# A change to a kernel

A Trainium2 kernel in raw Bass. Each change is traced through the code before it is run; then its result is given, and at the end why.

## The inputs

From the reference program:

~~~python
kernel_name = 'mk_lm_tower_d1_tok_ids1024_r4_69df43'
~~~

The reference program's inputs, by name, type and shape:

~~~text
x: int32 [32, 512]
L0_tok_W: float32 [256, 50257]
L0_attn_Win_f: float32 [1024, 256]
L0_attn_convw_f: float32 [512, 4]
L0_attn_convb_f: float32 [512]
L0_attn_Wx_f: float32 [80, 512]
L0_attn_Wdt_f: float32 [512, 16]
L0_attn_bdt_f: float32 [512]
L0_attn_Alog_f: float32 [512, 32]
L0_attn_Dp_f: float32 [512]
L0_attn_Wout_f: float32 [256, 512]
L0_attn_ln_g_f: float32 [256]
L0_attn_ln_b_f: float32 [256]
L0_attn_Win_b: float32 [1024, 256]
L0_attn_convw_b: float32 [512, 4]
L0_attn_convb_b: float32 [512]
L0_attn_Wx_b: float32 [80, 512]
L0_attn_Wdt_b: float32 [512, 16]
L0_attn_bdt_b: float32 [512]
L0_attn_Alog_b: float32 [512, 32]
L0_attn_Dp_b: float32 [512]
L0_attn_Wout_b: float32 [256, 512]
L0_attn_ln_g_b: float32 [256]
L0_attn_ln_b_b: float32 [256]
L0_attn_Wfuse: float32 [256, 512]
L0_attn_bfuse: float32 [256]
L0_ffn_ln1_weight: float32 [256]
L0_ffn_ln1_bias: float32 [256]
L0_ffn_ln2_weight: float32 [256]
L0_ffn_ln2_bias: float32 [256]
L0_ffn_qkv_weight: float32 [384, 256]
L0_ffn_proj_weight: float32 [256, 256]
L0_ffn_router_weight: float32 [256, 8]
L0_ffn_moe_w1: float32 [8, 256, 512]
L0_ffn_moe_w2: float32 [8, 512, 256]
~~~

## The kernel

This version passes the check below. Parts that the changes do not touch are left out, as marked.

~~~python
import numpy as np
from contextlib import ExitStack
import concourse.bass as bass
from concourse import mybir
F32 = mybir.dt.float32
F32R = mybir.dt.float32r
BF16 = mybir.dt.bfloat16
I32 = mybir.dt.int32
U32 = mybir.dt.uint32
ALU = mybir.AluOpType
ACT = mybir.ActivationFunctionType
AX_X = mybir.AxisListType.X
P = 128
# ... lines 14 to 19 left out
RK = 16
NX = 2 * NS + RK
DT_ROWS = (2 * NS, 3 * NS)
NXR = DT_ROWS[1] + RK
TAPS = 4
SEQ = 512
# ... lines 26 to 34 left out
def mamba_stage(nc, tok_ids, table, w, h1_dram):
    ctx = ExitStack()
    with ctx:
        def sb(name, shape, dt=F32):
            return ctx.enter_context(nc.sbuf_tensor(name, shape, dt))
        def sem(name):
            return ctx.enter_context(nc.semaphore(name))
# ... lines 42 to 60 left out
        ident = sb("ident", [P, P])
# ... lines 62 to 105 left out
        names = """c_tab cv xl_ok ld_win0 ld_win1 ld_w0 ld_w1 ld_ids prep_a win_ok split
# ... lines 107 to 109 left out
          fl_ok s_ps o_ps fo_ok sq_ok ss_ps rv_ok rr_ok f_ps fin_ok h1_st acc gt2 e_bc e_da e_tp e_h e_hc e_y""".split()
        S = {n: sem("m_" + n) for n in names}
# ... lines 112 to 122 left out
        def weights(eng, d):
# ... lines 124 to 133 left out
            for dst, name in ((convb, "convb"), (bdt, "bdt"), (dp, "Dp"), (lng, "ln_g")):
                eng.dma_start(dst[d][:], k[name]).then_inc(done, 16)
# ... lines 136 to 141 left out
        def _(sp):
# ... lines 143 to 151 left out
            def store_residual(s):
                sp.wait_ge(S["h0_ok"], s + 1)
                dst = h1_dram[bass.ds(s * SEQ, SEQ), :].rearrange("(j p) c -> p j c", p=P)
                sp.dma_start(dst, h0c[:, bass.ds(s % 2, 1)].squeeze(1)).then_inc(S["h1_st"], 16)
# ... lines 156 to 192 left out
        def _(pool):
# ... lines 194 to 199 left out
            pool.memset(ident[:], 0.0).then_inc(S["c_tab"], 1)
            pool.wait_ge(S["c_tab"], 4)
            pool.affine_select(out=ident[:], in_=ident[:], compare_op=ALU.not_equal, fill=1.0, base=0,
                               pattern=[[-1, P]], channel_multiplier=1).then_inc(S["c_tab"], 1)
            pool.wait_ge(S["c_tab"], 5)
            pool.affine_select(out=smask0[:], in_=ones[0:NS, :], compare_op=ALU.is_gt, fill=0.0, base=0,
# ... lines 206 to 234 left out
            def keep_residual(s):
# ... lines 236 to 239 left out
                pool.tensor_tensor(h0c[:, bass.ds(s % 2, 1)].squeeze(1), g[:],
                                   cvec[:].unsqueeze(1).to_broadcast([P, TT, DM]), ALU.add).then_inc(S["h0_ok"], 1)
            def add_rows(t, d, s):
# ... lines 243 to 247 left out
                dst = h1_dram[bass.ds(s * SEQ, SEQ), :].rearrange("(j p) c -> p j c", p=P)
                pool.dma_start(dst, fb[d][:], accum_op=ALU.add).then_inc(S["acc"], 16)
# ... lines 250 to 286 left out
        def _(act):
            weights(act, 1)
            def scan_weights():
# ... lines 290 to 295 left out
                for d in range(DIRS):
                    act.activation(amat[d][:], amat[d][:], ACT.Copy, scale=-1.0).then_inc(S["prep_a"], 1)
                act.wait_ge(S["prep_a"], 3 * DIRS)
            def row_var(t):
# ... lines 300 to 302 left out
                act.activation(r2[:], pss[:, 0:TT], ACT.Identity, bias=eps[:], scale=1.0 / DM).then_inc(S["rv_ok"], 1)
            def ln_apply(s):
# ... lines 305 to 307 left out
                for j in range(TT):
                    act.activation(xn[:, j, :], g[:, j, :], ACT.Identity, bias=shift[:, j:j + 1],
                                   scale=rstd[:, j:j + 1]).then_inc(S["xn_ok"], 1)
            def xt_copy(s):
                for k in range(KD):
                    act.wait_ge(S["xt_ps"], KD * s + k + 1)
                    act.activation(xt[0][:, k, :], pj[k][:], ACT.Copy).then_inc(S["xt_ok"], 1)
            def last_tap_and_bias(t, d, tiles):
                tap = TAPS - 1
                for m in tiles:
# ... lines 318 to 321 left out
                    act.activation(uc[d][:, m, :], pj[m][:], ACT.Identity, bias=convb[d][:, m:m + 1],
                                   scale=convw[d][:, m, tap:tap + 1]).then_inc(S["a_ok"], 1)
# ... lines 324 to 333 left out
            def xd_copy(t, d):
# ... lines 335 to 337 left out
                act.activation(xd[d][0:NXR, :], px[0:NXR, :], ACT.Copy).then_inc(S["xd_ok"], 1)
# ... lines 339 to 351 left out
            def softplus_exp(t, halves=range(NP)):
                for h in halves:
                    mm = slice(2 * h, 2 * h + 2)
# ... lines 355 to 357 left out
                    act.activation(y[:, mm, :], lg[:, mm, :], ACT.Exp, scale=-1.0).then_inc(S["y_ok"], 1)
            def softplus_sum(t, halves=range(NP)):
                for h in halves:
                    mm = slice(2 * h, 2 * h + 2)
# ... lines 362 to 364 left out
                    act.activation(wk[:, mm, :], y[:, mm, :], ACT.Identity, bias=1.0).then_inc(S["w_ok"], 1)
            def softplus_log(t, halves=range(NP)):
                for h in halves:
                    mm = slice(2 * h, 2 * h + 2)
                    act.wait_ge(S["w_ok"], NP * t + h + 1)
                    act.activation(lg[:, mm, :], wk[:, mm, :], ACT.Ln).then_inc(S["l_ok"], 1)
            def decays(t, d):
                for m in range(MD):
                    act.wait_ge(S["dt_ok"], t + 1)
                    act.activation(y[:, m, :], v[:, m, :], ACT.Exp, scale=amat[d][:, m, 0:1]).then_inc(S["da_ok"], 1)
            def project_copies(t):
                for k in range(KD):
# ... lines 377 to 380 left out
                    act.activation(fo[:, k, :], po[k][:], ACT.Copy).then_inc(S["fo_ok"], 1)
            def finish(t, d):
# ... lines 383 to 385 left out
                for j in range(TT):
                    act.wait_ge(S["f_ps"], 2 * t + j // 2 + 1)
                    act.activation(fb[d][:, j, :], po[j // 2][:, (j % 2) * DM:(j % 2 + 1) * DM], ACT.Copy,
                                   scale=r3[:, j:j + 1]).then_inc(S["fin_ok"], 1)
            def more_states(t, d):
                wait_apart(act, S["fl_ok"], 3 * t + 3)
                go = act.value_load(live[0:1, d:d + 1], min_val=0, max_val=1)
                with act.If(go > 0):
                    with act.Fori(1, NS) as n:
                        c = act.snap(act_count)
                        for m in range(MD):
                            act.wait_ge(S["e_h"], c * MD + m + 1)
                            act.wait_ge(S["h_ok"], MD * t + m + 1)
                            act.activation(y[:, m, :], v[:, m, :], ACT.Exp, scale=amat[d][:, m, bass.ds(n, 1)]
# ... lines 400 to 461 left out
        def _(pe):
            mm = nc.tensor.matmul
            pe.wait_ge(S["c_tab"], 5)
            def fused_bias():
                weights_in(pe)
                pe.wait_ge(S["rows_ok"], 1)
                for d in range(DIRS):
                    for k in range(KD):
                        mm(po[0][:, 0:DM], fo[:, 0, (d * KD + k) * P:(d * KD + k + 1) * P], wfus[d][:, k, :],
                           start=(d == 0 and k == 0), stop=False)
                mm(po[0][:, 0:DM], ones[0:1, :], bfus[:], start=False, stop=True).then_inc(S["ct_ok"], 1)
            def turn_x(s):
                pe.wait_ge(S["xn_ok"], TT * (s + 1))
                for k in range(KD):
                    if not (isinstance(s, int) and s == 0):
                        pe.wait_ge(S["vc_ok"], MD * (2 * s - 1) + k + 1)
                    for j in range(TT):
                        i = nc.tensor.transpose(pj[k][:, j * P:(j + 1) * P], xn[:, j, k * P:(k + 1) * P], ident[:])
                    i.then_inc(S["xt_ps"], 1)
            def in_proj(t, d, half, tiles):
                ps = ("u_ps", "z_ps")[half]
                for m in tiles:
# ... lines 484 to 489 left out
                    for k in range(KD):
                        for n, (wp, xp) in enumerate(PARTS):
                            i = mm(pj[m][:], win[d][wp][:, k, c:c + P], xt[xp][:, k, :],
                                   start=(k == 0 and n == 0), stop=(k == KD - 1 and n == 2))
                    i.then_inc(S[ps], 1)
            def x_dbl(t, d):
                if not (isinstance(t, int) and t == 0):
                    pe.wait_ge(S["fl_ok"], 3 * t)
                for m in range(MD):
                    pe.wait_ge(S["uc_ok"], MD * t + m + 1)
                    i = mm(px[0:NXR, :], wx[d][:, m, :], uc[d][:, m, :], start=(m == 0), stop=(m == MD - 1))
                i.then_inc(S["xd_ps"], 1)
            def dt_proj(t, d):
                pe.wait_ge(S["xd_ok"], t + 1)
                for m in range(MD):
                    pe.wait_ge(S["z_ok"], MD * t + m + 1)
                    rows = slice(DT_ROWS[m % 2], DT_ROWS[m % 2] + RK)
                    mm(pj[m][:], wdt[d][rows, m * P:(m + 1) * P], xd[d][rows, :], start=True, stop=True
                       ).then_inc(S["dt_ps"], 1)
            def dead_sums(t, d):
                pe.wait_ge(S["xm_ok"], t + 1)
                for m in range(MD):
                    i = mm(px[:, m:m + 1], wdta[d][2 * NS:NX, m * P:(m + 1) * P], xmax[2 * NS:NX, :],
                           start=True, stop=True)
                i.then_inc(S["qd_ps"], 1)
            def dead_count(t):
                pe.wait_ge(S["gt_ok"], 2 * t + 2)
                mm(px[:, 8:8 + MD], ones[:], dgt[:], start=True, stop=True).then_inc(S["cnt_ps"], 1)
            def state_sum(t):
# ... lines 519 to 523 left out
                mm(pss[:], smask0[:], bcp[:], start=True, stop=True).then_inc(S["s_ps"], 1)
            def out_proj(t, d):
                for k in range(KD):
                    if k == 0 and not (isinstance(t, int) and t == 0):
                        pe.wait_ge(S["fin_ok"], TT * t)
                    for m in range(MD):
                        pe.wait_ge(S["yz_ok"], NP * t + m // 2 + 1)
                        i = mm(po[k][:], wout[d][:, m, k * P:(k + 1) * P], yz[:, m, :],
                               start=(m == 0), stop=(m == MD - 1))
                    i.then_inc(S["o_ps"], 1)
            def row_squares(t, last=False):
# ... lines 535 to 537 left out
                for j in range(TT):
                    for k in range(KD):
                        i = mm(pss[:, j:j + 1], sq[:, k, j * P:(j + 1) * P], ones[:, 0:1],
                               start=(k == 0), stop=(k == KD - 1))
                i.then_inc(S["ss_ps"], 1)
            def fusion(t, d):
                pe.wait_ge(S["fo_ok"], KD * (t + 1))
                for h in range(2):
                    for jj in range(2):
                        j = 2 * h + jj
                        for k in range(KD):
                            i = mm(po[h][:, jj * DM:(jj + 1) * DM], fo[:, k, j * P:(j + 1) * P], wfus[d][:, k, :],
# ... lines 550 to 588 left out
        def _(dve):
# ... lines 590 to 639 left out
            def conv(t, d):
                for pair, n in ((0, 0), (0, 1), (0, 2), (1, 0), (1, 1), (1, 2)):
                    tap = TAPS - 2 - n
                    late, early = slice(n + 1, SEQ), slice(0, SEQ - n - 1)
                    to, of = (late, early) if d == 0 else (early, late)
                    for m in (2 * pair, 2 * pair + 1):
                        if n == 0:
                            dve.wait_ge(S["a_ok"], MD * t + m + 1)
                        else:
                            dve.wait_ge(S["cv"], PAD * MD * t + 6 * pair + 2 * (n - 1) + m % 2 + 1)
                        stt(uc[d][:, m, to], pj[m][:, of], convw[d][:, m, tap:tap + 1], uc[d][:, m, to],
                            ALU.mult, ALU.add).then_inc(S["cv"], 1)
            def bc_product(t, d):
                dve.wait_ge(S["xd_ok"], t + 1)
                if not (isinstance(t, int) and t == 0):
                    dve.wait_ge(S["s_ps"], t)
# ... lines 656 to 672 left out
            def pairs():
                return [(h, slice(2 * h, 2 * h + 2)) for h in range(NP)]
            def over_pair(row):
                return row.unsqueeze(1).to_broadcast([P, 2, SEQ])
            def softplus(t):
                for h, mm in pairs():
                    dve.wait_ge(S["w_ok"], NP * t + h + 1)
                    dve.wait_ge(S["l_ok"], NP * t + h + 1)
                    stt(wk[:, mm, :], wk[:, mm, :], 1.0, lg[:, mm, :], ALU.subtract, ALU.subtract
                        ).then_inc(S["g_ok"], 1)
                    dve.wait_ge(S["g_ok"], NP * t + h + 1)
                    tt(wk[:, mm, :], y[:, mm, :], wk[:, mm, :], ALU.subtract).then_inc(S["d0_ok"], 1)
# ... lines 685 to 687 left out
            def scan(t, d):
                step = slice(None) if d == 0 else slice(None, None, -1)
# ... lines 690 to 694 left out
            def dead_part(t, d):
                dve.wait_ge(S["s_ps"], t + 1)
                dve.wait_ge(S["fl_ok"], 3 * t + 2)
                for h, mm in pairs():
                    stt(qq[:, mm, :], over_pair(pss[:]), dall[:], v[:, mm, :], ALU.mult, ALU.mult
# ... lines 700 to 704 left out
            def outputs(t, d):
                dve.wait_ge(S["h_ok"], MD * (t + 1))
                tt(tp[:], tp[:], bb[d][:, 1, :].unsqueeze(1).to_broadcast([P, MD, SEQ]), ALU.mult
                   ).then_inc(S["hc_ok"], 1)
            def more_states(t, d):
                wait_apart(dve, S["fl_ok"], 3 * t + 3)
                go = dve.value_load(live[0:1, d:d + 1], min_val=0, max_val=1)
                step = slice(None) if d == 0 else slice(None, None, -1)
# ... lines 713 to 735 left out
            def sums(t):
                for h, mm in pairs():
                    dve.wait_ge(S["hc_ok"], t + 1)
                    dve.wait_ge(S["q2_ok"], MD * t + 2 * h + 2)
                    tt(tp[:, mm, :], tp[:, mm, :], qq[:, mm, :], ALU.add).then_inc(S["yv_ok"], 1)
            def gate(t, d):
# ... lines 742 to 744 left out
                for h, mm in pairs():
                    dve.wait_ge(S["yv_ok"], NP * t + h + 1)
                    tt(yz[:, mm, :], tp[:, mm, :], zs[d][:, mm, :], ALU.mult).then_inc(S["yz_ok"], 1)
# ... lines 748 to 753 left out
            bias_rows()
            xt_low(0)
            conv(0, 0)
            split_win(1)
            bc_product(0, 0)
            out_weights()
            dead_test(0, 0)
            dead_mask(0, 0)
            softplus(0)
            softplus_end(0)
            def slots(s):
                for d in range(DIRS):
                    t = 2 * s + d
                    conv(t + 1, 1 - d)
                    if d == 0:
                        ln_stats(s + 1)
                    dead_part(t, d)
                    scan(t, d)
                    bc_product(t + 1, 1 - d)
                    outputs(t, d)
                    more_states(t, d)
                    if d == 0:
                        xt_low(s + 1)
                    sums(t)
                    gate(t, d)
                    dead_test(t + 1, 1 - d)
                    softplus(t + 1)
                    dead_mask(t + 1, 1 - d)
                    softplus_end(t + 1)
            slots(0)
            with dve.Fori(1, NSEQ) as s:
                slots(s)
NCH = 32
BB = 16
NG = 4
NQ = 4
# ... lines 790 to 796 stand in the diff
V_BANK = (2, 3)
GD = NG * HD
TOP = 2
PAIR = 512
RING = 4
X_ROWS = NSEQ * SEQ + PAIR
XW = DM + 4
TOKEN, FIRST, AHEAD, SECOND = DM, DM + 1, DM + 2, DM + 3
PICKS = 14
ROUTES = 27
TABLES = 11 + NQ + 2 + 2 * NE + NQ
NT = NSEQ * SEQ // P
MASKED = -2.0 ** 127
def attention_stage(nc, w, h1_dram, out, xd_dram, both_all):
    ctx = ExitStack()
    with ctx:
        def sb(name, shape, dt=F32):
            return ctx.enter_context(nc.sbuf_tensor(name, shape, dt))
        wq = sb("a_wq", [P, KD, QT, P])
        wp = sb("a_wp", [P, 2, DM])
        wr = sb("a_wr", [P, KD, NE])
# ... lines 818 to 824 stand in the diff
        h1 = [sb(f"a_h1{i}", [P, TT, DM]) for i in range(RING)]
        stats = sb("a_stats", [P, TT, 6])
        mv = sb("a_mv", [P, TT, 2])
        ve = sb("a_ve", [P, 2, TT])
        rs1 = sb("a_rs1", [P, 2, TT])
        mean = sb("a_mean", [P, NCH * TT])
# ... lines 831 to 838 stand in the diff
        mx = sb("a_mx", [P, BB, NG])
        sm = sb("a_sm", [P, BB, NG])
        rs = sb("a_rs", [P, BB, NG])
        pt = sb("a_pt", [P, BB, P])
        ao = sb("a_ao", [P, 2, SEQ])
        fi = sb("a_fi", [P, TT, DM])
        hh = sb("a_hh", [P, TT, DM])
        bs = sb("a_bs", [P, TT, DM])
        st2 = sb("a_st2", [P, TT, 6])
        mv2 = sb("a_mv2", [P, TT, 2])
        ve2 = sb("a_ve2", [P, TT])
        rr2 = sb("a_rr2", [P, TT])
        x2t = sb("a_x2t", [P, KD, SEQ])
        lgc = sb("a_lgc", [P, TT, NE])
        expert = sb("a_expert", [P, NE])
        seen = sb("a_seen", [P, NE])
        ones = sb("a_ones", [P, P], BF16)
        before = sb("a_before", [P, P], BF16)
        top = sb("a_top", [P, TOP, TT])
        pick = [sb(f"a_pick{k}", [P, TT]) for k in range(TOP)]
        gap = sb("a_gap", [P, TT])
        odds = sb("a_odds", [P, TT])
        whole = sb("a_whole", [P, TT])
        first = sb("a_first", [P, TT])
        token = sb("a_token", [P, TT])
        flag = sb("a_flag", [P, TT, NE])
        rest = sb("a_rest", [P, TT, NE])
        hot = [sb(f"a_hot{k}", [P, TT, NE]) for k in range(TOP)]
        both = sb("a_both", [P, TT, NE], BF16)
        row = sb("a_row", [P, TT, NE])
        hrow = [sb(f"a_hrow{k}", [P, TT, NE]) for k in range(TOP)]
        dest = sb("a_dest", [P, TOP, TT])
        idx = sb("a_idx", [P, TOP, TT], I32)
        xs = [sb(f"a_xs{i}", [P, TT, XW]) for i in range(2)]
        A = [ctx.enter_context(nc.psum_tensor(f"a_pa{i}", [P, SEQ], F32)) for i in range(4)]
        B = [ctx.enter_context(nc.psum_tensor(f"a_pb{i}", [P, SEQ], F32)) for i in range(4)]
        names = """c0 ld_w ld_h0 ld_h1 ld_h2 ld_h3 st1 rq1 core_ok t1_ps lt_ok qk_ps qk_ok v_ps v_ok s_ps mx_ok
          sub_ok ex_ok su_ok rc_ok p_ok pt_ps pt_ok av_ps ao_ok pr_ps fi_ok hh_ok bs_ok st2 ve2 rr2 x2_ok t2_ps x2t_ok
          lg_ps lg_ok st_b rt rk_ps od_ok scat""".split()
        S = {n: ctx.enter_context(nc.semaphore("a_" + n)) for n in names}
        block = ctx.enter_context(nc.Block())
        def wait_apart(eng, *waits):
            waits = [(s, v if isinstance(v, int) else eng.to_reg(v)) for s, v in waits]
            eng.wait_ge(S["c0"], 1)
# ... lines 883 to 891 left out
        def _(sp):
            for dst, name in ((wq, "wq"), (wr, "wr")):
                src = w[name].rearrange("(k p) j e -> p k j e", p=P) if name == "wq" else \
                    w[name].rearrange("(k p) e -> p k e", p=P)
                sp.dma_start(dst[:], src).then_inc(S["ld_w"], 16)
# ... lines 897 to 899 left out
            def load(c):
                for j in range(TT):
                    sp.dma_start(h1[c % RING][:, j, :], h1_v[bass.ds(c * BB + 4 * j, 4), :, :]
                                 ).then_inc(S[f"ld_h{c % RING}"], 16)
            def results(c):
                for j in range(TT):
                    sp.dma_start(out_v[bass.ds(c * BB + 4 * j, 4), :, :], bs[:, j, :]).then_inc(S["st_b"], 16)
            def slot(c):
                if c > 0:
                    sp.wait_ge(S["bs_ok"], c)
                if c > 2:
                    sp.wait_ge(S["scat"], 16 * TT * TOP * (c - 2))
                if c + RING - 1 < NCH:
                    load(c + RING - 1)
                if c > 0:
                    results(c - 1)
            for c in range(RING - 1):
                load(c)
            for c in range(NCH + 1):
                slot(c)
            sp.wait_ge(S["st_b"], 16 * TT * NCH)
            for i in range(RING):
                sp.wait_ge(S[f"ld_h{i}"], 16 * TT * (NCH // RING))
        @block.gpsimd
        def _(pool):
            pool.memset(nh[:], -0.5).then_inc(S["c0"], 1)
            pool.wait_ge(S["c0"], 1)
            done = 1
            for tile, value in ((ident, 0.0), (cmask, 0.0), (vmask, 0.0), (gmask, 1.0)):
                pool.memset(tile[:], value).then_inc(S["c0"], 1)
                done += 1
                pool.wait_ge(S["c0"], done)
            pool.affine_select(out=gmask[:], in_=gmask[:], compare_op=ALU.is_ge, fill=0.0, base=0,
                               pattern=[[-HD, NG]], channel_multiplier=1).then_inc(S["c0"], 1)
            pool.wait_ge(S["c0"], done + 1)
            pool.affine_select(out=gmask[:], in_=gmask[:], compare_op=ALU.is_ge, fill=0.0, base=HD - 1,
                               pattern=[[HD, NG]], channel_multiplier=-1).then_inc(S["c0"], 1)
            pool.wait_ge(S["c0"], done + 2)
            done += 2
            pool.affine_select(out=ident[:], in_=ident[:], compare_op=ALU.not_equal, fill=1.0, base=0,
# ... lines 940 to 952 stand in the diff
                pool.memset(vmask[S_A * q:S_A * (q + 1), HD * q:HD * (q + 1)], 1.0).then_inc(S["c0"], 1)
                done += 1
                pool.wait_ge(S["c0"], done)
            pool.memset(ones[:], 1.0).then_inc(S["c0"], 1)
            pool.wait_ge(S["c0"], done + 1)
            pool.affine_select(out=before[:], in_=ones[:], compare_op=ALU.is_gt, fill=0.0, base=0,
                               pattern=[[1, P]], channel_multiplier=-1).then_inc(S["c0"], 1)
            pool.wait_ge(S["c0"], done + 2)
            done += 2
            for e in range(NE):
                pool.memset(expert[:, e:e + 1], float(e)).then_inc(S["c0"], 1)
                pool.wait_ge(S["c0"], done + 1)
                pool.memset(seen[:, e:e + 1], float(e * X_ROWS)).then_inc(S["c0"], 1)
                pool.wait_ge(S["c0"], done + 2)
                done += 2
            for q in range(NQ):
                pool.iota(token[S_A * q:S_A * (q + 1), :], [[4, TT]], base=q - BB, channel_multiplier=SEQ,
                          allow_small_or_imprecise_dtypes=True).then_inc(S["c0"], 1)
                pool.wait_ge(S["c0"], done + 1)
                done += 1
            assert done == TABLES
            def scales1(c):
                wait_apart(pool, (S["st1"], 2 * c + 2), (S["core_ok"], TT * c))
                pool.tensor_scalar(ve[:, 0, :], mv[:, :, 1], 1.0, EPS, ALU.mult, ALU.add).then_inc(S["rq1"], 1)
                pool.tensor_scalar(ve[:, 1, :], mv[:, :, 1], 1.0 + EPS, EPS * EPS, ALU.mult, ALU.add
                                   ).then_inc(S["rq1"], 1)
                pool.wait_ge(S["rq1"], 3 * c + 2)
                pool.tensor_tensor(rs1[:], ve[:], nh[:].unsqueeze(1).to_broadcast([P, 2, TT]), ALU.pow
                                   ).then_inc(S["rq1"], 1)
            def scales2(c):
                wait_apart(pool, (S["st2"], 2 * c + 2), (S["x2_ok"], TT * c))
                pool.tensor_scalar(ve2[:], mv2[:, :, 1], 1.0, EPS, ALU.mult, ALU.add).then_inc(S["ve2"], 1)
                pool.wait_ge(S["ve2"], c + 1)
                pool.tensor_tensor(rr2[:], ve2[:], nh[:], ALU.pow).then_inc(S["rr2"], 1)
            def per_row(tile, i):
                return tile[:, 4 * i:4 * i + 4, :].unsqueeze(3).to_broadcast([P, 4, NG, S_A])
            def normalise(c):
                for n, i in enumerate(BANKS):
# ... lines 991 to 993 left out
            def base(c):
# ... lines 995 to 997 left out
            def send(c, p):
                wait_apart(pool, (S["rt"], ROUTES * (c + 1)))
                for j in range(TT):
                    for k in range(TOP):
                        pool.indirect_dma_start(out=xd_dram, out_offset=bass.IndirectOffsetOnAxis(
                            ap=idx[:, k, j:j + 1].bitcast(U32), axis=0), in_=xs[p][:, j, :], in_offset=None
                            ).then_inc(S["scat"], 16)
            scales1(0)
            scales1(1)
            def slot(c, p):
                if not (isinstance(c, int) and c == 0):
                    scales2(c - 1)
                    base(c - 1)
                normalise(c)
                if c + 2 < NCH:
                    scales1(c + 2)
                if not (isinstance(c, int) and c < 2):
                    send(c - 2, p)
            slot(0, 0)
            slot(1, 1)
            for h in range(1, NCH // 2):
                slot(2 * h, 0)
                slot(2 * h + 1, 1)
            scales2(NCH - 1)
            base(NCH - 1)
            send(NCH - 2, 0)
            send(NCH - 1, 1)
            pool.wait_ge(S["scat"], 16 * TT * TOP * NCH)
        @block.scalar
        def _(act):
            act.wait_ge(S["ld_w"], 16 * 5)
            def lt_copy(c):
                for k in range(KD):
                    act.wait_ge(S["t1_ps"], KD * c + k + 1)
                    act.activation(lt[:, k, :], B[k][:], ACT.Identity, bias=lnb[:, 0, k:k + 1],
                                   scale=lnw[:, 0, k:k + 1]).then_inc(S["lt_ok"], 1)
            def q_copy(c, q):
# ... lines 1035 to 1048 stand in the diff
                each = B[2][GD:P, :].rearrange("p (b s) -> p b s", b=BB).unsqueeze(2)
                act.activation(vs[GD:P], each.to_broadcast([GD, BB, NG, S_A]), ACT.Copy).then_inc(S["qk_ok"], 1)
            def exp(c, n):
                i = BANKS[n]
                act.wait_ge(S["sub_ok"], 4 * c + n + 1)
                act.activation(ss[:, 4 * i:4 * i + 4], ss[:, 4 * i:4 * i + 4], ACT.Exp, scale=HD ** -0.5
                               ).then_inc(S["ex_ok"], 1)
            def pt_copy(c):
                for n, i in enumerate(BANKS):
                    act.wait_ge(S["pt_ps"], 4 * c + n + 1)
                    after(act, "av_ps", 4 * c)
                    act.activation(pt[:, 4 * i:4 * i + 4, :], A[i][:].rearrange("p (b n) -> p b n", b=4), ACT.Copy
                                   ).then_inc(S["pt_ok"], 1)
            def ao_copy(c):
                for n, i in enumerate(BANKS):
                    act.wait_ge(S["av_ps"], 4 * c + n + 1)
                    after(act, "pr_ps", 2 * c)
                    src = B[AV_BANK[n]][0:GD, :].rearrange("p (b q s) -> p q b s", b=4, q=NQ)
                    for h in range(2):
                        dst = ao[GD * h:GD * (h + 1), :, i * P:(i + 1) * P].rearrange("p q (b s) -> p q b s", b=4)
                        act.activation(dst, src[:, 2 * h:2 * h + 2], ACT.Copy).then_inc(S["ao_ok"], 1)
            def x2t_copy(c):
                for k in range(KD):
                    act.wait_ge(S["t2_ps"], KD * c + k + 1)
                    after(act, "lg_ps", c)
                    act.activation(x2t[:, k, :], A[2 + k][:], ACT.Identity, bias=lnb[:, 1, k:k + 1],
                                   scale=lnw[:, 1, k:k + 1]).then_inc(S["x2t_ok"], 1)
            def second_odds(c):
                act.wait_ge(S["rt"], ROUTES * c + PICKS)
                act.activation(odds[:], gap[:], ACT.Exp).then_inc(S["od_ok"], 1)
            act.wait_ge(S["c0"], TABLES)
            lt_copy(0)
            for q in range(NQ):
                q_copy(0, q)
            k_copy(0)
            vs_copy(0)
            lt_copy(1)
            def slot(c):
# ... lines 1087 to 1090 left out
                if c + 1 < NCH:
                    for q in range(NQ):
# ... lines 1093 to 1109 left out
                slot(2 * h)
                slot(2 * h + 1)
            x2t_copy(NCH - 1)
            second_odds(NCH - 2)
            second_odds(NCH - 1)
        @block.tensor
        def _(pe):
            mm = nc.tensor.matmul
            pe.wait_ge(S["ld_w"], 16 * 5)
            pe.wait_ge(S["c0"], TABLES)
            def values_before(c, ahead):
                return min(c + ahead + 1, NCH)
            def turn1(c):
                pe.wait_ge(S["core_ok"], TT * (c + 1))
                for k in range(KD):
                    if k == 0:
                        after(pe, "ao_ok", 8 * (c - 1))
                        after(pe, "qk_ok", QK * c)
                    for j in range(TT):
                        i = nc.tensor.transpose(B[k][:, j * P:(j + 1) * P], core[:, j, k * P:(k + 1) * P], ident[:])
                    i.then_inc(S["t1_ps"], 1)
            def qk(c):
                pe.wait_ge(S["lt_ok"], KD * (c + 1))
                for t in range(QT):
                    if t == 2:
                        after(pe, "v_ok", 2 * c - 1)
                    for k in range(KD):
                        i = mm(B[t][:], wq[:, k, t, :], lt[:, k, :], start=(k == 0), stop=(k == KD - 1))
                    i.then_inc(S["qk_ps"], 1)
            def turn_v(c):
                for i in range(2):
                    for bb_ in range(8):
                        b = 8 * i + bb_
                        rows = vs[GD:P, b].rearrange("p g s -> p (g s)")
                        n = nc.tensor.transpose(B[V_BANK[i]][:, bb_ * GD:(bb_ + 1) * GD], rows, ident[GD:P, GD:P])
                    n.then_inc(S["v_ps"], 1)
            def scores(c):
                pe.wait_ge(S["qk_ok"], QK * (c + 1))
                after(pe, "pt_ok", 4 * c)
# ... lines 1149 to 1157 stand in the diff
                    pe.wait_ge(S["p_ok"], 4 * c + n + 1)
                    if n < KD:
                        after(pe, "x2t_ok", KD * (c - 1) + n + 1)
                    for b in range(4):
                        o = nc.tensor.transpose(A[i][:, b * P:(b + 1) * P],
                                                ss[:, 4 * i + b, :, :].rearrange("p g t -> p (g t)"), ident[:])
                    o.then_inc(S["pt_ps"], 1)
            def products(c):
                for n, i in enumerate(BANKS):
                    if n == 0:
# ... lines 1168 to 1174 stand in the diff
                            pe.wait_ge(S["rt"], ROUTES * (c - 2) + PICKS + 2)
                    elif c + 1 < NCH:
                        pe.wait_ge(S["qk_ok"], QK * (c + 2))
                    pe.wait_ge(S["pt_ok"], 4 * c + n + 1)
                    for b in range(4):
                        o = mm(B[AV_BANK[n]][0:GD, b * P:(b + 1) * P], vb[:, 4 * i + b, :], pt[:, 4 * i + b, :],
                               start=True, stop=True)
                    o.then_inc(S["av_ps"], 1)
            def project(c):
                for n, j in enumerate(BANKS):
                    pe.wait_ge(S["ao_ok"], 8 * c + 2 * n + 2)
                    for q in range(2):
                        o = mm(A[j // 2][:, (j % 2) * DM:(j % 2 + 1) * DM], ao[:, q, j * P:(j + 1) * P], wp[:, q, :],
                               start=(q == 0), stop=(q == 1))
                    if n % 2:
                        o.then_inc(S["pr_ps"], 1)
            def turn2(c, p, last=False):
                pe.wait_ge(S["x2_ok"], TT * (c + 1))
                if not last:
                    pe.wait_ge(S["sub_ok"], 4 * (c + 1) + 2)
                for k in range(KD):
                    for j in range(TT):
                        i = nc.tensor.transpose(A[2 + k][:, j * P:(j + 1) * P], xs[p][:, j, k * P:(k + 1) * P],
                                                ident[:])
                    i.then_inc(S["t2_ps"], 1)
            def router(c):
                pe.wait_ge(S["x2t_ok"], KD * (c + 1))
                pe.wait_ge(S["v_ok"], 2 * values_before(c, 1))
                for j in range(TT):
                    for k in range(KD):
                        i = mm(B[3][:, j * NE:(j + 1) * NE], x2t[:, k, j * P:(j + 1) * P], wr[:, k, :],
                               start=(k == 0), stop=(k == KD - 1))
                i.then_inc(S["lg_ps"], 1)
            def ranks(c):
                pe.wait_ge(S["rt"], ROUTES * c + PICKS)
                pe.wait_ge(S["v_ok"], 2 * values_before(c, 2))
                for j in range(TT + 1):
                    out = B[3][:, (TT + j) * NE:(TT + j + 1) * NE]
                    for i in range(j):
                        n = mm(out, ones[:], both[:, i, :], start=(i == 0), stop=(j == TT and i == TT - 1))
                    if j < TT:
                        n = mm(out, before[:], both[:, j, :], start=(j == 0), stop=True)
# ... lines 1217 to 1247 left out
        def _(dve):
# ... lines 1249 to 1268 left out
            def v_copy(c):
                for i in range(2):
                    dve.wait_ge(S["v_ps"], 2 * c + i + 1)
                    after(dve, "av_ps", 4 * c)
                    tt(vb[:, 8 * i:8 * i + 8, :], B[V_BANK[i]][:].rearrange("p (b n) -> p b n", b=8),
                       vmask[:].unsqueeze(1).to_broadcast([P, 8, NG * HD]), ALU.mult).then_inc(S["v_ok"], 1)
            def less_max(c, banks):
                for n in banks:
                    i = BANKS[n]
                    each = A[i][:].rearrange("p (b g t) -> p b g t", b=4, g=NG)
                    dve.wait_ge(S["s_ps"], 4 * c + n + 1)
                    nc.vector.tensor_reduce(mx[:, 4 * i:4 * i + 4, :], each, AX_X, ALU.max).then_inc(S["mx_ok"], 1)
                    dve.wait_ge(S["mx_ok"], 4 * c + n + 1)
                    after(dve, "pt_ps", 4 * c)
                    tt(ss[:, 4 * i:4 * i + 4], each,
                       mx[:, 4 * i:4 * i + 4, :].unsqueeze(3).to_broadcast([P, 4, NG, S_A]), ALU.subtract
                       ).then_inc(S["sub_ok"], 1)
            def sums(c):
                for n, i in enumerate(BANKS):
# ... lines 1288 to 1297 left out
            def add_projection(c):
                for n, i in enumerate((1, 0)):
# ... lines 1300 to 1302 left out
                    tt(hh[:, 2 * i:2 * i + 2, :], A[i][:].rearrange("p (j e) -> p j e", j=2),
                       fi[:, 2 * i:2 * i + 2, :], ALU.add).then_inc(S["hh_ok"], 1)
            def stats2(c):
                for n, j in enumerate(BANKS):
# ... lines 1307 to 1321 left out
            def keep_logits(c):
# ... lines 1323 to 1325 left out
                nc.vector.tensor_copy(lgc[:], B[3][:, 0:TT * NE].rearrange("p (j e) -> p j e", j=TT)
                                      ).then_inc(S["lg_ok"], 1)
            def per_token(col):
                return col.unsqueeze(2).to_broadcast([P, TT, NE])
            def per_expert(tile):
                return tile[:].unsqueeze(1).to_broadcast([P, TT, NE])
            def pick_experts(c):
# ... lines 1333 to 1335 left out
                for k in range(TOP):
# ... lines 1337 to 1347 left out
                    if k == 0:
                        stt(rest[:], hot[0][:], MASKED, lgc[:], ALU.mult, ALU.add).then_inc(S["rt"], 1)
# ... lines 1350 to 1354 left out
            def next_rows(c):
                dve.wait_ge(S["rk_ps"], c + 1)
                tt(row[:], B[3][:, TT * NE:2 * TT * NE].rearrange("p (j e) -> p j e", j=TT), per_expert(seen), ALU.add
                   ).then_inc(S["rt"], 1)
                dve.wait_ge(S["rt"], ROUTES * c + PICKS + 1)
                tt(seen[:], seen[:], B[3][:, 2 * TT * NE:(2 * TT + 1) * NE], ALU.add).then_inc(S["rt"], 1)
            def place(c, p):
# ... lines 1362 to 1371 left out
                ts(token[:], token[:], float(BB), None, ALU.add).then_inc(S["rt"], 1)
# ... lines 1373 to 1383 left out
            dve.wait_ge(S["c0"], TABLES)
# ... lines 1385 to 1429 left out
HALF = 256
HT = HALF // P
MAX_PAIRS = NSEQ * SEQ // PAIR
def routing_stage(nc, both_all, expert, kept, plan):
    ctx = ExitStack()
    with ctx:
        def sb(name, shape, dt=F32):
            return ctx.enter_context(nc.sbuf_tensor(name, shape, dt))
        block_shape = [P, NTILE, NE]
        ident = sb("r_ident", [P, P])
        same = sb("r_same", [P, P])
# ... lines 1441 to 1456 left out
        S = {n: ctx.enter_context(nc.semaphore("r_" + n)) for n in "tab rows seq tot_ok counted few_ok kept_ps".split()}
        block = ctx.enter_context(nc.Block())
        @block.gpsimd
        def _(pool):
            n = 0
            for tile, value in ((ident, 0.0), (same, 0.0), (later, 0.0), (below, 0.0), (ones, 1.0)):
# ... lines 1463 to 1465 left out
            pool.affine_select(out=ident[:], in_=ident[:], compare_op=ALU.not_equal, fill=1.0, base=0,
# ... lines 1467 to 1469 left out
            for q in range(4):
                rows = slice(S_A * q, S_A * (q + 1))
                for g in range(4):
                    cols = slice(S_A * g, S_A * (g + 1))
                    pool.tensor_copy(same[rows, cols], ident[rows, rows]).then_inc(S["tab"], 1)
                    n += 1
                    pool.wait_ge(S["tab"], n)
                    if q >= g:
                        pool.tensor_scalar(later[rows, cols], ident[rows, rows], -1.0, None, ALU.mult
# ... lines 1479 to 1481 left out
                    pool.affine_select(out=below[rows, cols], in_=ones[rows, cols], compare_op=ALU.is_gt, fill=0.0,
                                       base=0, pattern=[[1, S_A]], channel_multiplier=-1).then_inc(S["tab"], 1)
# ... lines 1484 to 1487 left out
        def _(pe):
            pe.wait_ge(S["tab"], TABLES_R)
            flat = both_all[:].rearrange("p t e -> p (t e)")
            for i in range(2):
                cols = slice(SEQ * i, SEQ * (i + 1))
# ... lines 1493 to 1500 left out
        def _(dve):
# ... lines 1502 to 1504 left out
            for e in range(NE):
                nc.vector.memset(expert[:, e:e + 1], float(e)).then_inc(S["rows"], 1)
                nc.vector.memset(row0[:, e:e + 1], float(e * X_ROWS)).then_inc(S["rows"], 1)
            for i in range(MAX_PAIRS - 1):
                nc.vector.memset(steps[:, i:i + 1], float(PAIR * (i + 1))).then_inc(S["rows"], 1)
            dve.wait_ge(S["rows"], 2 * NE + MAX_PAIRS - 1)
# ... lines 1511 to 1522 left out
            for i in range(2):
                part = ps_part[i][:].rearrange("p (t e) -> p t e", e=NE)
                rows = rank[:, half * i:half * (i + 1), :]
                tt(rows, rows, part, ALU.add).then_inc(S["seq"], 1)
                n += 1
            dve.wait_ge(S["seq"], n)
            tt(rank[:], rank[:], ps_base[:, 0, :].unsqueeze(1).to_broadcast(block_shape), ALU.add).then_inc(S["seq"], 1)
# ... lines 1530 to 1537 left out
            tt(over[:], ps_base[:, 1, :].unsqueeze(2).to_broadcast(shape), steps[:].unsqueeze(1).to_broadcast(shape),
# ... lines 1539 to 1555 left out
def expert_stage(nc, w1_dram, w2_dram, lnw_dram, xd_dram, out, plan, expert, kept):
    ctx = ExitStack()
    with ctx:
        def sb(name, shape, dt=F32):
            return ctx.enter_context(nc.sbuf_tensor(name, shape, dt))
        ident = sb("e_ident", [P, P])
# ... lines 1562 to 1580 left out
        names = """c0 zeroed zst ld_w0 ld_w1 hi_ok w1_ok w2_ok ld_x0 ld_x1 t_ps xf_ok xt_ok split f1_ps af_ok a_ok f2_ps y_ok st0 st1
          slot_ok part_ok share_ok to_ok""".split()
        S = {n: ctx.enter_context(nc.semaphore("e_" + n)) for n in names}
        block = ctx.enter_context(nc.Block())
        def wait_apart(eng, *waits):
            waits = [(S[s], v if isinstance(v, int) else eng.to_reg(v)) for s, v in waits]
            eng.wait_ge(S["c0"], 1)
            for semaphore, value in waits:
                eng.wait_ge(semaphore, value)
        def experts(eng, name, turn, weights=None, weights_ahead=None):
            done = eng.alloc_register(name)
            eng.reg_mov(done, 0)
            with eng.Fori(0, NE // 2) as pair:
                for i in range(2):
                    e = 2 * pair + i
                    turns = eng.value_load(plan[0:1, 0, bass.ds(e, 1)], min_val=1, max_val=MAX_PAIRS)
                    if weights:
                        weights(pair, i, eng.snap(done))
                    with eng.Fori(0, turns) as c:
                        turn(pair, i, c, eng.snap(done))
                        eng.reg_add(done, done, 1)
                    if weights_ahead:
                        weights_ahead(pair, i)
            return eng.snap(done)
        @block.sync
        def _(sp):
# ... lines 1607 to 1614 left out
            def turn(pair, i, c, q):
                for n in range(2):
                    sp.wait_ge(S["t_ps"], 2 * q + n + 1)
                    sp.wait_ge(S["slot_ok"], 2 * q + n + 1)
                    rows = xd_dram[bass.ds((2 * pair + i) * X_ROWS + c * PAIR + n * HALF, HALF), :]
                    sp.dma_start(x[n][:], rows.rearrange("(p j) c -> p j c", p=P)).then_inc(S[f"ld_x{n}"], 16)
# ... lines 1621 to 1628 left out
        def _(pool):
            pool.memset(zero[:], 0.0).then_inc(S["zeroed"], 1)
            pool.wait_ge(S["zeroed"], 1)
            pool.iota(zero[:, :, TOKEN], [[1, PAIR // P]], base=NSEQ * SEQ, channel_multiplier=PAIR // P,
                      allow_small_or_imprecise_dtypes=True).then_inc(S["zeroed"], 1)
            pool.memset(ident[:], 0.0).then_inc(S["c0"], 1)
            pool.wait_ge(S["c0"], 1)
            pool.affine_select(out=ident[:], in_=ident[:], compare_op=ALU.not_equal, fill=1.0, base=0,
                               pattern=[[-1, P]], channel_multiplier=1).then_inc(S["c0"], 1)
# ... lines 1638 to 1646 left out
            def weights(pair, i, q):
                e = 2 * pair + i
                wait_apart(pool, ("w1_ok", e + 1), ("w2_ok", e + 1))
                pool.wait_ge(S["c0"], 2)
# ... lines 1651 to 1653 left out
            def turn(pair, i, c, q):
# ... lines 1655 to 1666 left out
        def _(pe):
            mm = nc.tensor.matmul
# ... lines 1669 to 1671 left out
            pe.wait_ge(S["c0"], 2)
            def transposes(n):
                for k in range(KD):
                    for j in range(HT):
                        i = nc.tensor.transpose(pt[n][:, k, j * P:(j + 1) * P], x[n][:, j, k * P:(k + 1) * P], ident[:])
# ... lines 1677 to 1684 left out
            def first_product(q, i):
                pe.wait_ge(S["xt_ok"], 2 * q + 4)
                for m in range(MF):
                    pe.wait_ge(S["af_ok"], 4 * q + m + 1)
                    for k in range(KD):
                        for s, (wp, xp) in enumerate(PARTS):
                            o = mm(p1[m][:], w1[i][wp][:, k, m * P:(m + 1) * P], xt[xp][:, k, :],
                                   start=(k == 0 and s == 0), stop=(k == KD - 1 and s == 2))
                    o.then_inc(S["f1_ps"], 1)
            def second_product(q, i):
                for n in range(2):
                    pe.wait_ge(S["y_ok"], HT * (2 * q + n + 1))
                    for j in range(HT):
                        for m in range(MF):
                            if n == 0 and j == 0:
                                pe.wait_ge(S["a_ok"], 4 * q + m + 5)
                            for s, (wp, ap) in enumerate(PARTS):
                                o = mm(p2[n][:, j, :], a[ap][:, m, (n * HT + j) * P:(n * HT + j + 1) * P],
                                       w2[i][wp][:, m, :], start=(m == 0 and s == 0), stop=(m == MF - 1 and s == 2))
                    o.then_inc(S["f2_ps"], 1)
            def turn(pair, i, c, q):
                pe.wait_ge(S["w1_ok"], 2 * pair + i + 1)
# ... lines 1707 to 1709 left out
                pe.wait_ge(S["w2_ok"], 2 * pair + i + 1)
# ... lines 1711 to 1713 left out
        def _(act):
# ... lines 1715 to 1719 left out
            def move(q, n):
                act.wait_ge(S["t_ps"], 2 * q + n + 3)
                act.wait_ge(S["xt_ok"], 2 * q + n + 1)
                for k in range(KD):
                    o = act.activation(xf[n][:, k, :], pt[n][:, k, :], ACT.Identity, bias=ln[:, 1, k:k + 1],
                                       scale=ln[:, 0, k:k + 1])
                o.then_inc(S["xf_ok"], 1)
            def weights_high(i, loads):
                act.wait_ge(S[f"ld_w{i}"], 32 * loads)
                act.activation(w1[i][0][:], w1s[i][:], ACT.Copy).then_inc(S["hi_ok"], 1)
                act.activation(w2[i][0][:], w2s[i][:], ACT.Copy).then_inc(S["hi_ok"], 1)
# ... lines 1731 to 1733 left out
            def weights(pair, i, q):
                act.wait_ge(S["f2_ps"], 2 * q + 2)
                weights_high(1 - i, pair + i + 1)
# ... lines 1737 to 1740 left out
            def y_out(q, n):
                act.wait_ge(S["f2_ps"], 2 * q + n + 3)
                act.wait_ge(S["share_ok"], 2 * q + n + 1)
                for j in range(HT):
                    act.activation(y[n][:, j, :], p2[n][:, j, :], ACT.Copy, scale=share[n][:, j:j + 1]
                                   ).then_inc(S["y_ok"], 1)
            def turn(pair, i, c, q):
# ... lines 1748 to 1756 left out
        def _(dve):
# ... lines 1758 to 1775 left out
            def split_x(q, n):
                dve.wait_ge(S["xf_ok"], 2 * q + n + 3)
                dve.wait_ge(S["f1_ps"], 4 * q + 1)
                half = slice(n * HALF, (n + 1) * HALF)
# ... lines 1780 to 1788 left out
            def weights_ahead(pair, i):
                dve.wait_ge(S["hi_ok"], 4 * pair + 2 * i + 3)
                tt(w1[1 - i][1][:], w1s[1 - i][:], w1[1 - i][0][:].bitcast(F32), ALU.subtract).then_inc(S["w1_ok"], 1)
            def weights(pair, i, q):
                dve.wait_ge(S["hi_ok"], 4 * pair + 2 * i + 2)
# ... lines 1794 to 1799 left out
            def turn(pair, i, c, q):
                for m in range(MF):
                    split_a(q, m)
                for n in range(2):
                    shares(q, n, 2 * pair + i)
# ... lines 1805 to 1807 left out
def build(nc, h, out):
    h1_dram = nc.dram_tensor("h1_rows", [NSEQ * SEQ, DM], F32).ap()
    xd_dram = nc.dram_tensor("expert_in", [NE * X_ROWS, XW], F32).ap()
# ... lines 1811 to 1822 left out
def mamba_layout(i):
    out = {}
    for d, suffix in enumerate("fb"):
# ... lines 1826 to 1839 left out
def attention_layout(i):
    f = "L0_ffn_"
    w = i[f + "qkv_weight"].reshape(NG, NQ + 2, HD, DM)
    ln = {n: np.stack([per_chunk(i[f + "ln1_" + n]), per_chunk(i[f + "ln2_" + n])], 1) for n in ("weight", "bias")}
    return dict(
        wq=w.transpose(3, 1, 0, 2).reshape(DM, QT, P),
        wp=i[f + "proj_weight"].reshape(DM, NG, 2, 2, HD).transpose(2, 1, 4, 3, 0).reshape(P, 2, DM),
# ... lines 1847 to 1869 left out
~~~

## The check

Each version is built for the chip and then run in the instruction-level simulator with its race detector on. The run must end, and the outputs must be finite and agree with the reference within bounds. A version can fail by a data race, a semaphore race, a deadlock, NaN or inf, wrong values, a read of memory that it has not written, or a refusal by the build. The simulator fills memory that was never written with NaN and refuses most reads of bytes that still belong to an earlier tile.

## Change 1, to the kernel above

~~~diff
--- before.py
+++ after.py
@@ -790,7 +790,7 @@
 HD = 16
 S_A = 32
 NE = 8
-QK = NQ + NG + 1
+QK = 2 * NQ + 2 * NG + 1
 QT = 3
 BANKS = (2, 3, 0, 1)
 AV_BANK = (0, 1, 3, 2)
@@ -818,7 +818,9 @@
         lnw = sb("a_lnw", [P, 2, KD])
         lnb = sb("a_lnb", [P, 2, KD])
         ident = sb("a_ident", [P, P])
-        cmask = sb("a_cmask", [P, S_A])
+        cmask = sb("a_cmask", [S_A, S_A], BF16)
+        crow = sb("a_crow", [S_A, NQ, S_A], BF16)
+        ccol = sb("a_ccol", [S_A, 4 * NG, S_A], BF16)
         vmask = sb("a_vmask", [P, NG * HD])
         gmask = sb("a_gmask", [GD, NG])
         nh = sb("a_nh", [P, TT])
@@ -831,8 +833,8 @@
         r1 = sb("a_r1", [P, NCH * TT])
         core = sb("a_core", [P, TT, DM])
         lt = sb("a_lt", [P, KD, SEQ])
-        qt = sb("a_qt", [GD + S_A, BB, NQ, S_A])
-        kb = sb("a_kb", [GD + S_A, BB, NG, S_A])
+        qt = sb("a_qt", [2 * GD, BB // 2, NQ, S_A])
+        kb = sb("a_kb", [2 * GD, BB // 2, NG, S_A])
         vs = sb("a_vs", [P, BB, NG, S_A])
         vb = sb("a_vb", [P, BB, NG * HD])
         ss = sb("a_ss", [P, BB, NG, S_A])
@@ -940,13 +942,11 @@
                                pattern=[[-1, P]], channel_multiplier=1).then_inc(S["c0"], 1)
             pool.wait_ge(S["c0"], done + 1)
             done += 1
-            rows = slice(GD, GD + S_A)
-            pool.affine_select(out=cmask[rows, :], in_=cmask[rows, :], compare_op=ALU.is_ge, fill=MASKED, base=0,
+            pool.affine_select(out=cmask[:], in_=cmask[:], compare_op=ALU.is_ge, fill=MASKED, base=0,
                                pattern=[[-1, S_A]], channel_multiplier=1).then_inc(S["c0"], 1)
             pool.wait_ge(S["c0"], done + 1)
-            for n, (tile, of) in enumerate(((kb, cmask[rows, :]), (qt, ident[rows, rows]))):
-                pool.tensor_copy(tile[rows].rearrange("p b g t -> p (b g) t"),
-                                 of.unsqueeze(1).to_broadcast([S_A, BB * NG, S_A])).then_inc(S["c0"], 1)
+            for n, (tile, of, times) in enumerate(((ccol, cmask[:], 4 * NG), (crow, ident[0:S_A, 0:S_A], NQ))):
+                pool.tensor_copy(tile[:], of.unsqueeze(1).to_broadcast([S_A, times, S_A])).then_inc(S["c0"], 1)
                 pool.wait_ge(S["c0"], done + 2 + n)
             done += 3
             for q in range(NQ):
@@ -1035,14 +1035,17 @@
                 act.wait_ge(S["qk_ps"], QT * c + q // 2 + 1)
                 after(act, "s_ps", 4 * c)
                 rows = slice(GD * (q % 2), GD * (q % 2 + 1))
-                act.activation(qt[0:GD, :, q, :], B[q // 2][rows, :].rearrange("p (b s) -> p b s", b=BB), ACT.Copy
-                               ).then_inc(S["qk_ok"], 1)
+                each = B[q // 2][rows, :].rearrange("p (b h s) -> p h b s", h=2, s=S_A)
+                for h in range(2):
+                    act.activation(qt[GD * h:GD * (h + 1), :, q, :], each[:, h], ACT.Copy).then_inc(S["qk_ok"], 1)
             def k_copy(c):
                 act.wait_ge(S["qk_ps"], QT * (c + 1))
                 after(act, "s_ps", 4 * c)
+                each = B[2][0:GD, :].rearrange("p (b h s) -> p h b s", h=2, s=S_A)
                 for g in range(NG):
-                    act.activation(kb[0:GD, :, g, :], B[2][0:GD, :].rearrange("p (b s) -> p b s", b=BB), ACT.Copy,
-                                   scale=gmask[:, g:g + 1]).then_inc(S["qk_ok"], 1)
+                    for h in range(2):
+                        act.activation(kb[GD * h:GD * (h + 1), :, g, :], each[:, h], ACT.Copy,
+                                       scale=gmask[:, g:g + 1]).then_inc(S["qk_ok"], 1)
             def vs_copy(c):
                 act.wait_ge(S["qk_ps"], QT * (c + 1))
                 after(act, "v_ps", 2 * c)
@@ -1149,9 +1152,12 @@
                 for n, i in enumerate(BANKS):
                     if n == 2:
                         after(pe, "hh_ok", 2 * c)
+                    mm(A[i][:], crow[:].rearrange("p q s -> p (q s)"), ccol[:].rearrange("p b t -> p (b t)"),
+                       start=True, stop=False)
                     for b in range(4):
-                        o = mm(A[i][:, b * P:(b + 1) * P], qt[:, 4 * i + b].rearrange("p q s -> p (q s)"),
-                               kb[:, 4 * i + b].rearrange("p g t -> p (g t)"), start=True, stop=True)
+                        rows = slice(GD * (b % 2), GD * (b % 2 + 1))
+                        o = mm(A[i][:, b * P:(b + 1) * P], qt[rows, 2 * i + b // 2].rearrange("p q s -> p (q s)"),
+                               kb[rows, 2 * i + b // 2].rearrange("p g t -> p (g t)"), start=False, stop=True)
                     o.then_inc(S["s_ps"], 1)
             def turn_p(c):
                 for n, i in enumerate(BANKS):
@@ -1168,7 +1174,7 @@
                         pe.wait_ge(S["v_ok"], 2 * (c + 1))
                     if n < 2:
                         if c + 1 < NCH:
-                            pe.wait_ge(S["qk_ok"], QK * (c + 1) + 2 * n + 2)
+                            pe.wait_ge(S["qk_ok"], QK * (c + 1) + 4 * n + 4)
                     elif n == 2:
                         after(pe, "lg_ok", c)
                         if not (isinstance(c, int) and c < 2):
~~~

### Trace

1. The diff, hunk by hunk.
   - `QK` goes from NQ+NG+1 = 9 to 2*NQ+2*NG+1 = 17. It scales the `qk_ok` waits.
   - `cmask` becomes [32, 32] BF16. `crow` [32, 4, 32] and `ccol` [32, 16, 32] are new, both BF16.
   - `qt` and `kb` go from [96, 16, 4, 32] to [128, 8, 4, 32] F32.
   - Pool: `affine_select` now covers all of `cmask`, and two copies fill `ccol` and `crow` instead of rows 64-95 of `kb` and `qt`; semaphore `c0`.
   - `q_copy` and `k_copy`: two activations for each former one, reading banks B[0..2], writing both partition halves, and incrementing `qk_ok`.
   - `scores`: one BF16 mask matmul over each A[i], then four matmuls with K = 64 on alternating row halves, `start=False`.
   - `products`: the partial wait becomes `QK*(c+1) + 4*n + 4`.

2. `c0` count. After `nh` the value is 1, after four memsets 5, after two gmask selects 7, after ident 8. The cmask select waits for 9, and the copies wait for `done + 2 + n` = 10 and 11. Then `done += 3` gives 11. This matches the leading 11 of `TABLES`, so the following waits keep their values.

3. Who writes the mask operands before PE reads them? `cmask` is zeroed in the memset loop, then selected, with a wait between. `ccol` copies it after the wait for 9. `crow` copies `ident[0:S_A, 0:S_A]`, whose select was waited for at 8. PE starts with `pe.wait_ge(S["c0"], TABLES)`. Every byte of both tiles is written: 32 x 4 x 32 and 32 x 16 x 32. -2^127 is a power of two and exact in BF16. The SBUF operands are legal for Pool.

4. Mask value. The product is sum over r of ident[r, s] * cmask[r, t] = cmask[s, t], repeated over q on output rows and (b, g) on columns. `pattern=[[-1, S_A]], channel_multiplier=1` keeps t <= s, as before. `ccol` has 4*NG = 16 blocks of 32 = 512 columns, one bank. Values match the old 96-row contraction.

5. Indices of the split. `"p (b h s) -> p h b s"` with h=2, s=32 gives b = 8 from 512 columns. Batch 2b'+h goes to `qt[64h:64h+64, b']`. In `scores`, batch 4i+b is read at rows b%2, index 2i+b//2. For i=0: b=0 → (0,0), b=1 → (1,0), b=3 → (1,1). For i=3, b=3: batch 15 → (1,7). For i=1, b=2: batch 6 → (0,3). All are right and within 8. `kb` is laid out alike. Its input and `gmask` scale both lie on partitions 0-63, with output at 0 or 64. Start partition 64 with 64 lanes ends at 127.

6. Does the `qk_ok` count agree? Per chunk there are 4*2 from q, 4*2 from k and 1 from vs = 17. `scores(0)` waits 17 and `scores(1)` waits 34; the last chunk, 31, waits 544. `products(c)` at n=0 waits QK*(c+1)+4, which is q 0 and 1, the readers of B[0]; n=1 waits +8, the readers of B[1]. AV_BANK begins (0, 1), so bank and wait match. n=3 waits QK*(c+2). `turn1` waits QK*c. No wait mixes increments of different engines, since all are by Act in order.

7. Overwriting `qt`/`kb`: each copy has `after(act, "s_ps", 4 * c)`, so all four banks' matmuls of the previous chunk are complete. `s_ps` rides on the last matmul of a bank, and the Trainium skill's TensorE page has matmuls completing in program order. This closes for both halves.

8. Accumulation bits. The mask matmul has M = 128 and N = 512 with `start=True`. By the skill's PSUM page it clears the bank's bits in all four quadrants, overwrites and sets them. The four `start=False` matmuls then add, each on its own 128 columns. Writing the entire bank first touches no bytes that the old four did not touch after the same waits (`pt_ok`, `hh_ok`). Different operand dtypes inside the group still end in fp32 PSUM. The values are sound if writes are serial.

9. Are they serial? The K slices are `rows = slice(GD * (b % 2), GD * (b % 2 + 1))`: b=0 occupies array rows 0-63, b=1 rows 64-127, b=2 rows 0-63, b=3 rows 64-127. Start partitions choose the row group. All four write A[i], output partitions 0-127. For n=0, i=2: b=0 writes columns 0-127 of A[2], and b=1 writes columns 128-255 of A[2], with no wait between them. For i=0, the last trip's second half, the same happens in A[0].

10. What orders two such writes? The Trainium skill's PSUM page says that different row tiles may not access one PSUM bank at the same time, that software must synchronise them, and that two TensorE writes from different row tiles of one tiling mode into one bank and quadrant raise the collision error. Before the change every score matmul used rows 0-95 from row 0, so consecutive ones shared array rows. Now neighbours are disjoint row tiles and may overlap. Ordered completion does not separate their streaming. The mask matmul, on rows 0-31, overlaps b=0's rows but is disjoint from b=1's.

11. Does printed code already do this elsewhere? `dt_proj` alternates rows through `DT_ROWS[m % 2]`, but writes `pj[m]`, a different bank each time. `fused_bias` puts K=1 after K=128 in po[0], which share array rows. `turn_v` uses only rows 64-127. No printed pair puts disjoint row tiles back to back in one bank, so nothing there shows the overlap to be tolerated.

12. Space: `qt` and `kb` each shrink from 8192 to 4096 bytes per partition, while `crow` (256) and `ccol` (1024) add little. Growth is negative.

13. Weighing. Counts, layout, mask and initialisation close. The remaining fault is the unordered pair of row tiles in one A bank, met from `scores(0)` on. It needs the detector to model TensorE row tiles; if it treats the PE queue as order enough, the outputs should agree. The forecast is a PSUM bank conflict, with real room for a pass.

Verdict before the run: it fails with a data race (chance of passing: 41 in 100).

### Result

The version failed with a data race.

~~~text
PsumBankConflict: PSUM bank conflict (core 0): PE WRITE(a_pa2) and the earlier PE WRITE(a_pa2) both use PSUM bank 2, partitions 0-31, and nothing orders them: the earlier instruction is PE instruction #5883 and engine PE is only synchronized with PE instructions through #5873. PSUM collision: two Tensor Engine matmuls from different row tiles (stationary operands at SBUF partitions 0 and 64, tiling mode 64x128) write the same PSUM bank quadrant (partitions 0-127 and 0-127) without ordering. The PE array runs different row tiles of one tiling mode concurrently; on trn2 this is NRT error 1004 (PSUM_COLLISION) at 4 or more fp32 columns per matmul and silently wrong sums at 1-2 columns.
Prior Instruction I-8176 :  PE Matmult out=[dt.float32@a_pa2_set:[[512, 128], [1, 128]]] in=[dt.float32@a_kb_set+512:[[1024, 64], [1, 128]], dt.float32@a_qt_set+512:[[1024, 64], [1, 128]]] start_tensor_calc=False stop_tensor_calc=True tile_size=(64, 128) tile_position=(0, 0) 
Current Instruction I-8177 :  PE Matmult out=[dt.float32@a_pa2_set+128:[[512, 128], [1, 128]]] in=[dt.float32@a_kb_set+66048:[[1024, 64], [1, 128]], dt.float32@a_qt_set+66048:[[1024, 64], [1, 128]]] start_tensor_calc=False stop_tensor_calc=True tile_size=(64, 128) tile_position=(64, 0) 
~~~

## Trying a fix

Steps 9 and 10 found it: `a_pa2` is A[2], the first bank in `scores`; I-8176 is b=0 at `tile_position=(0, 0)`, I-8177 is b=1 at `(64, 0)`. A repair must make PE wait for the row-0 matmuls before row 64 writes that bank; order b as 0, 2, 1, 3, so one wait suffices.

~~~diff
--- before.py
+++ after.py
@@ -877,5 +877,5 @@
         names = """c0 ld_w ld_h0 ld_h1 ld_h2 ld_h3 st1 rq1 core_ok t1_ps lt_ok qk_ps qk_ok v_ps v_ok s_ps mx_ok
           sub_ok ex_ok su_ok rc_ok p_ok pt_ps pt_ok av_ps ao_ok pr_ps fi_ok hh_ok bs_ok st2 ve2 rr2 x2_ok t2_ps x2t_ok
-          lg_ps lg_ok st_b rt rk_ps od_ok scat""".split()
+          lg_ps lg_ok st_b rt rk_ps od_ok scat low_ps""".split()
         S = {n: ctx.enter_context(nc.semaphore("a_" + n)) for n in names}
         block = ctx.enter_context(nc.Block())
@@ -1155,8 +1155,12 @@
                     mm(A[i][:], crow[:].rearrange("p q s -> p (q s)"), ccol[:].rearrange("p b t -> p (b t)"),
                        start=True, stop=False)
-                    for b in range(4):
+                    for b in (0, 2, 1, 3):
+                        if b == 1:
+                            pe.wait_ge(S["low_ps"], 4 * c + n + 1)
                         rows = slice(GD * (b % 2), GD * (b % 2 + 1))
                         o = mm(A[i][:, b * P:(b + 1) * P], qt[rows, 2 * i + b // 2].rearrange("p q s -> p (q s)"),
                                kb[rows, 2 * i + b // 2].rearrange("p g t -> p (g t)"), start=False, stop=True)
+                        if b == 2:
+                            o.then_inc(S["low_ps"], 1)
                     o.then_inc(S["s_ps"], 1)
             def turn_p(c):
~~~

The increment rides on b=2, so the wait also covers the mask matmul and b=0, which complete earlier. Afterwards b=1 and b=3 share one row tile, and `s_ps` still rides on b=3. The new count is one per bank, four per chunk, and each later increment follows the wait on PE, so it cannot race or deadlock. Left are the mixed-dtype group, the mask in BF16 and left-out lines that may assume the old counts; none looks wrong. Chance of passing: 86 in 100.

The patched version stopped with an error in the simulator.

~~~text
RuntimeError: I-8177: start=False matmul into a_pa2 outside an open accumulation group in that PSUM bank (none started, already stopped, or the data belongs to another group): missing start=True?
~~~

### A second try, on top of the first

The first fault no longer shows, but the run stopped before b=1, so the added wait is not yet proven; a second fault now shows. I-8176 was b=0 in the first message, so I-8177 is likely b=2 in the order 0, 2, 1, 3. In `scores` the mask matmul opens one group over all 512 columns of `a_pa2` with `start=True, stop=False`. Then b=0 says `start=False, stop=True`, and its stop on columns 0-127 closes the group for the bank. The next matmul, `start=False` on columns 256-383, finds none open. The change gave all four matmuls `stop=True`, though they share one start. A repair can close the group once, on the last issued, b=3; a `start=True` on each would drop the mask. `ranks` and `fused_bias` pair each start with one stop, so they stand.

~~~diff
--- before.py
+++ after.py
@@ -1160,5 +1160,5 @@
                         rows = slice(GD * (b % 2), GD * (b % 2 + 1))
                         o = mm(A[i][:, b * P:(b + 1) * P], qt[rows, 2 * i + b // 2].rearrange("p q s -> p (q s)"),
-                               kb[rows, 2 * i + b // 2].rearrange("p g t -> p (g t)"), start=False, stop=True)
+                               kb[rows, 2 * i + b // 2].rearrange("p g t -> p (g t)"), start=False, stop=(b == 3))
                         if b == 2:
                             o.then_inc(S["low_ps"], 1)
~~~

Each bank then has one start, by the mask, and one stop, by b=3, with the three matmuls between them inside an open group. The wait on `low_ps` still stands before b=1, and `s_ps` still lets the readers in only after b=3. The new risk is a group followed by columns instead of by bank, which could leave columns 0-383 open when DVE reads them; that the stop of b=0 ended the group for b=2 speaks against it. Chance of passing: 84 in 100.

The patched version passed the check.

The run confirms that the wait on `low_ps` and the single stop on b=3 together pass. The first try ran the wait without the single stop and was refused; no run tested the single stop without the wait, and the patched version was not run on a chip. The wait cures the overlap but gives up concurrency between the two row halves within a bank. In the first try, "must make PE wait" is too strong: keeping every matmul of a bank, the mask's included, on one row half needs no such wait. No other printed place needs mending.

## Why change 1 failed

The rule that decides the case stands in the Trainium skill's PSUM page: two row tiles of one tiling mode may not write one bank quadrant unordered, and disjoint columns do not help. Before the change every score matmul took partitions 0-95, so neighbours shared array rows.

A second rule showed once the order was mended. The simulator lets these score matmuls, with `start=False`, run only inside a group that is still open in their bank, and a stop on part of the columns ended it there. Here the mask matmul's one start therefore takes one stop, on the last score matmul. On a chip the early stop changes nothing, since that page gives `last_mm` no observable effect. So the second try's hunk satisfies only the simulator's check; the part that a chip needs is the order that the first try added.

The overlap is also real on a chip: the page reports error 1004 at 4 or more fp32 columns, and these matmuls have 128. This kernel was not run on one.

The trace in hindsight. The forecast was right. Steps 9 and 10 decided it.

One side remark is false. Step 9 says "For i=0, the last trip's second half, the same happens in A[0]"; `BANKS` is (2, 3, 0, 1), so i = 0 is n = 2, the third of four trips. Step 11 holds as written: it speaks only of printed pairs, and parts of the kernel are left out.

Step 8 weighed the accumulation bits but passed over `stop=True` on all four score matmuls. Step 13 therefore errs with "The remaining fault is the unordered pair": the second run stopped on the group. Its guess that the outputs should agree if the PE queue were order enough falls too, because the version, which issues b in the order 0, 1, 2, 3, would have been refused at b=1, the first matmul after the stop of b=0.

Step 13's doubt, whether the detector models row tiles, is settled: it does. The counts of `qk_ok`, 17 per chunk, recount correctly, and the patched version passed with them.

To carry over. When a change splits a matmul's contraction over different SBUF start partitions, list the row tile and the PSUM bank of each consecutive matmul. Different row tiles of one tiling mode with no wait or explicit drain between them must not write the same bank quadrant, even when their columns are disjoint; a bank for each row tile is the simple way. Where several matmuls share one start, give them one stop, on the last issued.
